# A change to a kernel

A Trainium2 kernel in raw Bass. Each change is traced through the code before it is run; then its result is given, and at the end why.

## The inputs

From the reference program:

~~~python
kernel_name = 'mk_adaln_ffn_d1_seqx_r2_412dc3'
~~~

The reference program's inputs, by name, type and shape:

~~~text
x: float32 [32, 128, 512]
itok_B_0_63: int32 [32]
L0_cond_W: float32 [64, 512, 512]
L0_cond_b: float32 [64, 512]
L0_ffn_w_gate: float32 [1536, 512]
L0_ffn_w_up: float32 [1536, 512]
L0_ffn_w_down: float32 [512, 1536]
~~~

## The kernel

This version passes the check below. Parts that the changes do not touch are left out, as marked.

~~~python
from contextlib import ExitStack
import concourse.bass as bass
from concourse import mybir
B, S, H = 32, 128, 512
CATS = 64
INNER = 1536
BLOCK = 32
P = 128
CHUNK = 512
CHUNKS = B * S // CHUNK
BPC = CHUNK // S
KH = H // P
NT = INNER // P
ROW = NT * CHUNK
PIECE_TILES = 3
PIECE = PIECE_TILES * CHUNK
Q = NT // PIECE_TILES
PIECES = Q * CHUNKS
WCOLS = INNER * H // P
WBLOCKS = WCOLS // BLOCK
TILE_BLOCKS = 512 // BLOCK
SLICES = 3
WSLICES = WCOLS // 512
BANKS = 6
PASS1 = (6, 5, 6, 5, 6, 6, 0, 0)
LEAD = 8
RING = 4
SPILLED = 19
KEPT = PIECES - SPILLED
AHEAD = 6
PASS2 = {5: (0, 0, 3, 4), 6: (4, 4, 4, 4), 7: (4, 4, 1, 0)}
MSLOTS = 4
ACT_MAG = 3
TURNED = 7
FLIP_AT = 2
HALVED = 2
GATE_AT = 6
LOCAL = 4
LOADED = PIECES - LOCAL
UP_SLOTS = (5, 0, 1, 2, 3, 4, 7, 6, 5, 0, 1, 2, 3, 4, 7, 6, 5, 0, 1, 2, 3, 4, 7, 6, 1, 2, 3, 4)
EVEN_AT, ODD_AT = 16, 17
WARM = 12
MAXIMA = [(0, 1), (1, 1)] + [(k, 2) for k in range(2, PIECES - 2, 2)] + [(PIECES - 2, 1), (PIECES - 1, 1)]
ACT_QMAX = 32767.0
W_QMAX = 7.0
TINY = 1e-12
ROUND = 1.5 * 2.0 ** 23
ROUND32 = ROUND * 32
RMAX = bass.bass_isa.ReduceOp.max
def adaln_ffn(nc, x, cats, cond_w, cond_b, w_gate, w_up, w_down, out):
    f32, f16, i16 = mybir.dt.float32, mybir.dt.float16, mybir.dt.int16
    i32, u16, bf16 = mybir.dt.int32, mybir.dt.uint16, mybir.dt.bfloat16
    ALU, ACT, AX = mybir.AluOpType, mybir.ActivationFunctionType, mybir.AxisListType
    gate_dram = nc.dram_tensor("gate_scratch", (PIECES, P, PIECE), f32, kind="Internal").ap()
    up_dram = nc.dram_tensor("up_scratch", (PIECES, P, PIECE), f32, kind="Internal").ap()
    prod_dram = nc.dram_tensor("product_scratch", (SPILLED, P, PIECE), f32, kind="Internal").ap()
    ctx = ExitStack()
    with ctx:
        arena = ctx.enter_context(nc.sbuf_tensor("arena", [P, 207 * 1024], mybir.dt.uint8))
        base = nc.sbuf_base - 207 * 1024
        def place(name, offset, shape, dt):
            return nc.alloc_sbuf_tensor_at(name, [P] + shape, dt, offset=base + offset)
        K = 1024
        wt_gate = place("wt_gate", 0, [2, KH, INNER], f16)
        prod_ring = place("prod_ring", 0, [RING, PIECE], f32)
        prod_kept = place("prod_kept", 24 * K, [KEPT - 2 * RING, PIECE], f32)
        cond_head = place("cond_head", 24 * K, [CHUNKS - 1, KH, CHUNK], f32)
        xq_head = place("xq_head", 24 * K, [CHUNKS - 1, KH, 2, CHUNK], f16)
        bias_rows = place("bias_rows", 80 * K, [H], f32)
        onehot = place("onehot", 82 * K, [B], f32)
        xcode = place("xcode", 84 * K, [KH * CHUNK], i16)
        wd_tile = place("wd_tile", 88 * K, [INNER], f32)
        wq = place("wq", 80 * K, [512], i16)
        ramp = place("ramp", 94 * K, [32], f32)
        ramp_turned = place("ramp_turned", 94 * K + 128, [32], f32)
        spare = place("spare", 95 * K, [CHUNK], f16)
        code = place("code", 80 * K, [2, PIECE], i16)
        sigq = place("sigq", 86 * K, [PIECE], u16)
        cmag = place("cmag", 89 * K, [2, PIECE], i16)
        act_codes = place("act_codes", 0, [PIECES, PIECE], i16)
        wt_up = place("wt_up", 96 * K, [2, KH, INNER], f16)
        wt_down = place("wt_down", 120 * K, [2, NT, H], f16)
        w_ring = place("w_ring", 96 * K, [BPC, KH, H], f32)
        x_ring = place("x_ring", 128 * K, [BPC, H], f32)
        xt = place("xt", 136 * K, [2, KH, S], f32)
        R = 144 * K
        wf = place("wf", R, [WSLICES, 512], f32)
        wparts = place("wparts", R + 24 * K, [TURNED, 2, 512], f16)
        parts_mid = place("parts_mid", 140 * K, [2, 2, 512], f16)
        parts_late = place("parts_late", 88 * K, [WSLICES - TURNED - 2, 2, 512], f16)
        stage = place("stage", R + 36 * K, [2, PIECE_TILES, CHUNK], f32)
        gate_ring = place("gate_ring", R, [RING, PIECE], f32)
        sig = place("sig", R + 24 * K, [2, PIECE], f32)
        back_ring = place("back_ring", R, [AHEAD, PIECE], f32)
        cond_last = place("cond_last", R + 48 * K, [1, KH, CHUNK], f32)
        xq_last = place("xq_last", R + 48 * K, [1, KH, 2, CHUNK], f16)
        up_ring = place("up_ring", R, [AHEAD, PIECE], f32)
        up_extra = place("up_extra", R + 48 * K, [1, PIECE], f32)
        umag = place("umag", 96 * K, [MSLOTS, PIECE], i16)
        junk = place("junk", 108 * K, [2, 2 * PIECE], bf16)
        o_even = place("o_even", 96 * K, [Q, 2, PIECE_TILES, CHUNK], f16)
        o_odd_head = place("o_odd_head", R + 44 * K, [Q // 2, 2, PIECE_TILES, CHUNK], f16)
        o_odd_tail = place("o_odd_tail", 0, [Q // 2, 2, PIECE_TILES, CHUNK], f16)
        gate_odd = place("gate_odd", R, [PIECE], f32)
        ocode = place("ocode", R + 6 * K, [2, PIECE], i16)
        sgn = place("sgn", R + 12 * K, [2, PIECE], i16)
        gate_even = place("gate_even", R + 30 * K, [PIECE], f32)
        x_res = place("x_res", R + 36 * K, [2, H], f32)
        y_out = place("y_out", R + 40 * K, [2, H], f32)
        x_tail = place("x_tail", R + 30 * K, [2, H], f32)
        y_tail = place("y_tail", R, [2, H], f32)
        C = R + 56 * K
        wstep = place("wstep", C, [3, WBLOCKS], f32)
        wrecip = place("wrecip", C + 2304, [3, WBLOCKS], f32)
        ident32 = place("ident32", C + 4608, [P], f32)
        ident16 = place("ident16", C + 5120, [P], f16)
        bias = place("bias", C + 5376, [B, KH], f32)
        cat_f = place("cat_f", C + 5888, [B], f32)
        cat_row = place("cat_row", C + 6016, [B], i32)
        part_f = place("part_f", C + 6176, [1], f32)
        cond_max = place("cond_max", C + 6208, [CHUNKS + 2], f32)
        tile_max = place("tile_max", C + 6272, [2, PIECES + 1], f32)
        p_max = place("p_max", C + 6560, [PIECES], f32)
        o_max = place("o_max", C + 6688, [PIECES], f32)
        NS = 48
        scal = place("scal", C + 6816, [NS], f32)
        cat_id = place("cat_id", C + 7008, [B], i32)
        assert C + 7136 <= 207 * K
        up_early = place("up_early", C, [1, PIECE], f32)
        def cond_chunk_at(i):
            last = isinstance(i, int) and i == CHUNKS - 1
            return cond_last[:, 0:1, :, :] if last else cond_head[:, bass.ds(i, 1), :, :]
        def xq_at(i, part):
            last = isinstance(i, int) and i == CHUNKS - 1
            return xq_last[:, 0:1, :, part, :] if last else xq_head[:, bass.ds(i, 1), :, part, :]
        def parts_at(slot, h):
            if not isinstance(slot, int) or slot < TURNED:
                return wparts[:, bass.ds(slot, 1), h, :].rearrange("p a c -> p (a c)")
            return (parts_mid if slot < TURNED + 2 else parts_late)[:, slot - TURNED
                    if slot < TURNED + 2 else slot - TURNED - 2, h, :]
        def act_piece(n):
            return act_codes[:, bass.ds(n, 1), :].rearrange("p a n -> p (a n)")
        def gate_piece(j):
            return (j + LEAD) % PIECES
        def product_at(j):
            if j >= PIECES - RING:
                return gate_ring[:, j % RING, :]
            return prod_ring[:, j % RING, :] if j < SPILLED + RING else prod_kept[:, j - SPILLED - RING, :]
        def back_slot(k):
            return (k + RING) % AHEAD
        def up_place(p):
            slot = UP_SLOTS[p]
            return up_ring[:, slot, :] if slot < AHEAD else (up_early if slot > AHEAD else up_extra)[:, 0, :]
        def up_before(p):
            return max((i for i in range(p) if UP_SLOTS[i] == UP_SLOTS[p]), default=None)
        def up_count(p):
            return 16 * UP_SLOTS[:p + 1].count(UP_SLOTS[p])
        def max_piece(k):
            return (k + 2) % PIECES
        def used_after(k):
            return next(n + 1 for n, (at, count) in enumerate(MAXIMA) if at <= k < at + count)
        def load_of(k):
            return k if k < LOADED - 2 else k - LOCAL
        def max_of(p):
            return p if p < LOADED - 2 else p + LOCAL
        def up_again(q):
            return up_place(LOADED - 2 + q % 2)
        def gate_again(q):
            return (gate_odd if q % 2 else gate_even)[:, :]
        def o_slot(h, q):
            if h == 0:
                return o_even[:, q, :, :, :]
            return o_odd_head[:, q, :, :, :] if q < Q // 2 else o_odd_tail[:, q - Q // 2, :, :, :]
        def stored(n, side):
            return 16 * (PIECES // 2 * side + Q // 2 * (n // Q) + n % Q // 2 + 1)
        def mag_by_act(j):
            return j % ACT_MAG == 0
        def mags_to(j):
            return sum(mag_by_act(i) == mag_by_act(j) for i in range(j + 1))
        def due(count, at, of):
            return -(-(at + 1) * count // of) + -at * count // of
        names = iter(range(NS))
        def scalar_column():
            n = next(names)
            return scal[:, n:n + 1]
        psum = [ctx.enter_context(nc.psum_tensor(f"bank{n}", [P, CHUNK], f32)) for n in range(6)]
        wt_bank = ctx.enter_context(nc.psum_tensor("wt_bank", [P, 2, KH, P], f16))
        bias_bank = ctx.enter_context(nc.psum_tensor("bias_bank", [P, 512], f32))
        def up_bank(i, n):
            if isinstance(i, int) and i == 2 * CHUNKS - 1 and n >= BANKS:
                return bias_bank[:, :] if n % 2 else wt_bank[:, :, :, :].rearrange("p h k n -> p (h k n)").bitcast(f32)
            return psum[n % BANKS][:, :]
        wt_bank32 = wt_bank[:, :, :, :].rearrange("p h k n -> p (h k n)").bitcast(f32)
        def half_bank(r, m):
            return ((psum[0], psum[2], psum[3], wt_bank32), (psum[1], bias_bank, psum[0], wt_bank32))[r][m]
        def down_bank(h, r):
            if h == 0:
                return psum[r][:, :]
            if r < 2:
                return psum[BPC + r][:, :]
            if r == 2:
                return wt_bank[:, :, :, :].rearrange("p h k n -> p (h k n)").bitcast(f32)
            return bias_bank[:, :]
        TURN_BANKS = (wt_bank, bias_bank, psum[5], psum[4], psum[3], psum[2])
        def turn_bank(n):
            bank = TURN_BANKS[n if n < len(TURN_BANKS) else n % 2]
            if bank is wt_bank:
                return wt_bank[:, :, :, :]
            return bank[:, :].bitcast(f16).rearrange("p (h k n) -> p h k n", h=2, k=KH)
        def sem(name):
            return ctx.enter_context(nc.semaphore(name))
        idx_in, bias_in, wup_in = sem("idx_in"), sem("bias_in"), sem("wup_in")
        wgate_in = [sem(f"wgate_in{m}") for m in range(KH)]
        w_in = [sem(f"w_in{n}") for n in range(BPC)]
        w_head_in = [sem(f"w_head_in{n}") for n in range(HALVED)]
        w_quarter_in = [sem(f"w_quarter_in{n}") for n in range(KH - 1)]
        halves_copied = sem("halves_copied")
        x_in = [sem(f"x_in{n}") for n in range(BPC)]
        ident_made, kx_made, spare_made = sem("ident_made"), sem("kx_made"), sem("spare_made")
        onehot_made, bias_summed, bias_ready = sem("onehot_made"), sem("bias_summed"), sem("bias_ready")
        x_turned, x_copied = sem("x_turned"), sem("x_copied")
        cond_done, cond_copied = sem("cond_done"), sem("cond_copied")
        last_half_done, last_half_copied = sem("last_half_done"), sem("last_half_copied")
        w_rounded, w_stepped = sem("w_rounded"), sem("w_stepped")
        w_high, w_low = sem("w_high"), sem("w_low")
        w_turned, w_copied = sem("w_turned"), sem("w_copied")
        wt_flipped = [sem(f"wt_flipped{n}") for n in range(TURNED, WSLICES)]
        wt_ready = [sem(f"wt_ready{n}") for n in range(SLICES)]
        wscale_ready = sem("wscale_ready")
        wblocks_maxed = sem("wblocks_maxed")
        wdown_tile_in, wdown_maxed = sem("wdown_tile_in"), sem("wdown_maxed")
        wdown_in = [sem(f"wdown_in{m}") for m in range(KH)]
        xcode_made, xhigh_made, xq_ready = sem("xcode_made"), sem("xhigh_made"), sem("xq_ready")
        xcode_scalar = sem("xcode_scalar")
        tile_done, tile_copied, piece_maxed = sem("tile_done"), sem("tile_copied"), sem("piece_maxed")
        part_maxed = sem("part_maxed")
        stage_out = [sem(f"stage_out{n}") for n in range(2)]
        gate_in = [sem(f"gate_in{n}") for n in range(RING)]
        code_made, sig_made, sigq_made = sem("code_made"), sem("sig_made"), sem("sigq_made")
        neg_made, mag_vector, mag_scalar = sem("neg_made"), sem("mag_vector"), sem("mag_scalar")
        product_made = sem("product_made")
        product_out = [sem(f"product_out{n}") for n in range(RING)]
        back_in = [sem(f"back_in{n}") for n in range(AHEAD)]
        act_made = sem("act_made")
        up_in = [sem(f"up_in{n}") for n in range(AHEAD + 2)]
        umag_made, max_used = sem("umag_made"), sem("max_used")
        up_again_in = [sem(f"up_again_in{n}") for n in range(2)]
        gate_again_in = [sem(f"gate_again_in{n}") for n in range(2)]
        sgn_made, signed_made = sem("sgn_made"), sem("signed_made")
        ucode_made, prod_used = sem("ucode_made"), sem("prod_used")
        ocode_made, ohigh_made, o_ready = sem("ocode_made"), sem("ohigh_made"), sem("o_ready")
        xres_in = [sem(f"xres_in{n}") for n in range(2)]
        y_out_done = [sem(f"y_out_done{n}") for n in range(2)]
        xtail_in, ytail_made = sem("xtail_in"), sem("ytail_made")
        ytail_out = [sem(f"ytail_out{n}") for n in range(3)]
        left_done, right_done = sem("left_done"), sem("right_done")
        ky_made = sem("ky_made")
        out_done, y_made, piece_used = sem("out_done"), sem("y_made"), sem("piece_used")
        third_signed, third_coded = sem("third_signed"), sem("third_coded")
        third_high, third_ready = sem("third_high"), sem("third_ready")
        head_signs, head_codes = sem("head_signs"), sem("head_codes")
        half_coded, half_high, half_ready = sem("half_coded"), sem("half_high"), sem("half_ready")
        part_max, all_max = sem("part_max"), sem("all_max")
        scalar_step, scale_ready = sem("scalar_step"), sem("scale_ready")
        pm = [scalar_column() for _ in range(8)]
        am = [scalar_column() for _ in range(8)]
        (WG, COND, WU, WD, GATE, ACTV, UP, PROD) = range(8)
        w_mul = [scalar_column() for _ in range(3)]
        w_div = [scalar_column() for _ in range(3)]
        s_x, k_x = scalar_column(), scalar_column()
        s_g, k_g, s_u, k_u = (scalar_column() for _ in range(4))
        c_p, s_p, k_p = (scalar_column() for _ in range(3))
        c_o, s_o, k_o, k_y = (scalar_column() for _ in range(4))
        tmp = [scalar_column() for _ in range(3)]
        least, capped = scalar_column(), scalar_column()
        R_X, R_GATE, R_ACT, R_UP, R_PROD = 1, 2, 3, 4, 5
        x_flat = x
        wg_view = w_gate.rearrange("(n p) h -> p n h", p=P)
        wu_view = w_up.rearrange("(n p) h -> p n h", p=P)
        wd_view = w_down.rearrange("(m p) i -> p m i", p=P)
        wf_down = wf[:, :, :].rearrange("p (m j) c -> p m (j c)", m=KH)
        def piece_rows(dram, n):
            return dram[bass.ds(n, 1), :, :].rearrange("a p n -> (a p) n")
        def held(eng, value):
            if not isinstance(value, int):
                eng.compute_val(value)
            return value
        block = ctx.enter_context(nc.Block())
        @block.sync
        def _(sp):
            def load_x_batch(i, r, first):
                b = BPC * i + r
                if not first:
                    turned = held(sp, b - BPC + 1)
                    sp.wait_ge(idx_in, 16)
                    sp.wait_ge(x_turned, turned)
                sp.dma_start(x_ring[:, r, :],
                             x_flat[bass.ds(b, 1), :, :].rearrange("a s d -> (a s) d")).then_inc(x_in[r], 16)
            def load_w_batch(i, r, first):
                b = BPC * i + r
                cat = sp.value_load(cat_id[0:1, bass.ds(b, 1)], min_val=0, max_val=CATS - 1)
                sp.wait_ge(idx_in, 16)
                if not first:
                    sp.wait_ge(cond_done, b - BPC + 1)
                rows = cond_w[bass.ds(cat, 1), :, :].rearrange("a (p k) h -> p (a k) h", k=KH)
                if first and r == 0:
                    for k in range(KH):
                        sp.dma_start(w_ring[:, r, k:k + 1, :], rows[:, k:k + 1, :])\
                            .then_inc(w_quarter_in[k] if k < KH - 1 else w_in[r], 16)
                        if k == 1:
                            load_x_batch(0, 1, True)
                elif first and r < HALVED:
                    sp.dma_start(w_ring[:, r, 0:KH // 2, :], rows[:, 0:KH // 2, :]).then_inc(w_head_in[r], 16)
                    sp.dma_start(w_ring[:, r, KH // 2:KH, :], rows[:, KH // 2:KH, :]).then_inc(w_in[r], 16)
                else:
                    sp.dma_start(w_ring[:, r, :, :], rows).then_inc(w_in[r], 16)
            sp.dma_start(cat_id[0:1, :], cats.rearrange("(a n) -> a n", a=1)).then_inc(idx_in, 16)
            load_x_batch(0, 0, True)
            sp.wait_ge(idx_in, 16)
            for r in range(BPC):
                load_w_batch(0, r, True)
                if 1 <= r < BPC - 1:
                    load_x_batch(0, r + 1, True)
            def load_chunk(i):
                for r in range(BPC):
                    load_x_batch(i, r, False)
                    load_w_batch(i, r, False)
                    if isinstance(i, int) and 0 <= BPC * i + r - GATE_AT < WSLICES:
                        n = BPC * i + r - GATE_AT
                        sp.dma_start(wf[:, n, :], wg_view[:, n, :]).then_inc(wgate_in[n // SLICES], 16)
            for i in range(1, 5):
                load_chunk(i)
            with sp.Fori(5, CHUNKS) as i:
                load_chunk(i)
            sp.wait_ge(w_low, WSLICES)
            sp.dma_start(wf[:, :, :], wu_view).then_inc(wup_in, 16)
            for flipped in wt_flipped[2:]:
                sp.wait_ge(flipped, 32)
            with sp.Fori(0, KH) as m:
                sp.wait_ge(idx_in, 16)
                sp.wait_ge(wdown_maxed, m + 1)
                sp.dma_start(wd_tile[:, :], wd_view[:, bass.ds(m, 1), :].rearrange("p a i -> p (a i)"))\
                    .then_inc(wdown_tile_in, 16)
            sp.wait_ge(w_low, 2 * WSLICES)
            for m in range(KH):
                sp.dma_start(wf_down[:, m, :], wd_view[:, m, :]).then_inc(wdown_in[m], 16)
            def load_gate(j):
                n = gate_piece(j)
                sp.wait_ge(stage_out[n % Q % 2], stored(n, 0))
                sp.dma_start(gate_ring[:, j % RING, :], piece_rows(gate_dram, n)).then_inc(gate_in[j % RING], 16)
            def store_product(j):
                sp.wait_ge(product_made, j + 1)
                sp.dma_start(piece_rows(prod_dram, j), prod_ring[:, j % RING, :]).then_inc(product_out[j % RING], 16)
            sp.wait_ge(w_low, 3 * WSLICES)
            for w_slot in range(SLICES):
                sp.wait_ge(wt_ready[w_slot], 64 * KH)
            for j in range(RING):
                load_gate(j)
            for j in range(PIECES - RING):
                sp.wait_ge(code_made, j + 1)
                load_gate(j + RING)
                if 1 <= j <= SPILLED:
                    store_product(j - 1)
            for k in range(SPILLED):
                sp.wait_ge(product_out[k % RING], 16 * (k // RING) + 16)
                if k < AHEAD - RING:
                    sp.wait_ge(sigq_made, PIECES - AHEAD + RING + k + 1)
                else:
                    sp.wait_ge(act_made, KEPT + k - AHEAD + 1)
                sp.dma_start(back_ring[:, back_slot(k), :], piece_rows(prod_dram, k)).then_inc(back_in[back_slot(k)], 16)
            def load_up(p):
                n, before = max_piece(max_of(p)), up_before(p)
                if p < AHEAD:
                    sp.wait_ge(act_made, PIECES - AHEAD + p + 1)
                elif before is not None:
                    sp.wait_ge(umag_made, max_of(before) + 1)
                elif UP_SLOTS[p] == AHEAD:
                    sp.wait_ge(tile_done, 2 * NT * CHUNKS)
                sp.wait_ge(stage_out[n % Q % 2], stored(n, 1))
                sp.dma_start(up_place(p), piece_rows(up_dram, n)).then_inc(up_in[UP_SLOTS[p]], 16)
            def load_gate_again(n, q):
                sp.dma_start(gate_again(q), piece_rows(gate_dram, n)).then_inc(gate_again_in[q % 2], 16)
            def load_again(n, q):
                sp.dma_start(up_again(q), piece_rows(up_dram, n)).then_inc(up_again_in[q % 2], 16)
                load_gate_again(n, q)
            def load_x(b, r):
                sp.dma_start(x_res[:, r % 2, :], x_flat[bass.ds(b, 1), :, :].rearrange("a s d -> (a s) d"))\
                    .then_inc(xres_in[r % 2], 16)
            for p in range(LOADED - 2):
                load_up(p)
            for q, at in ((0, EVEN_AT), (1, ODD_AT)):
                sp.wait_ge(umag_made, max_of(at) + 1)
                load_gate_again(q, q)
                load_up(LOADED - 2 + q)
            sp.wait_ge(tile_copied, 2 * NT * CHUNKS)
            for q in range(2):
                sp.dma_start(piece_rows(up_dram, PIECES - 2 + q), stage[:, q, :, :].rearrange("p t c -> p (t c)"))\
                    .then_inc(stage_out[q], 16)
            for q in range(2):
                sp.wait_ge(stage_out[q], 16 * PIECES)
            sp.wait_ge(umag_made, PIECES - 2)
            for q in range(2):
                load_x(q, q)
            for n in range(Q + 1):
                sp.wait_ge(umag_made, PIECES - 1 if n == 0 else PIECES)
                sp.wait_ge(ucode_made, n + 1)
                sp.wait_ge(sgn_made, n + 1)
                load_again(n + 2, n)
            for n in range(Q + 1, 2 * Q + 1):
                sp.wait_ge(ucode_made, n + 1)
                sp.wait_ge(sgn_made, n + 1)
                load_again(n + 2, n)
            def finish_chunk(i, pairs_left, last):
                for r in range(BPC // 2 if last else BPC):
                    if r < pairs_left:
                        used = held(sp, Q * i + 2 * Q + r + 2)
                        sp.wait_ge(idx_in, 16)
                        sp.wait_ge(ucode_made, used)
                        sp.wait_ge(sgn_made, used)
                        load_again(Q * i + 2 * Q + r + 3, r + 1)
                    made = held(sp, BPC * i + r + 1)
                    sp.wait_ge(idx_in, 16)
                    sp.wait_ge(y_made, made)
                    sp.dma_start(out[bass.ds(BPC * i + r, 1), :, :].rearrange("a s h -> (a s) h"),
                                 y_out[:, r % 2, :]).then_inc(y_out_done[r % 2], 16)
                    if not last:
                        load_x(BPC * i + r + 2, r)
            with sp.Fori(0, CHUNKS - 3) as i:
                finish_chunk(i, BPC, False)
            finish_chunk(CHUNKS - 3, 1, False)
            finish_chunk(CHUNKS - 2, 0, False)
            sp.wait_ge(sgn_made, PIECES - 1)
            sp.dma_start(x_tail[:, :, :], x_flat[B - 2:B, :, :].rearrange("a s d -> s a d")).then_inc(xtail_in, 16)
            finish_chunk(CHUNKS - 1, 0, True)
            for n, (b, cols) in enumerate(((B - 2, slice(0, H)), (B - 1, slice(0, H // 2)), (B - 1, slice(H // 2, H)))):
                sp.wait_ge(ytail_made, n + 1)
                sp.dma_start(out[b, :, cols], y_tail[:, b - B + 2, cols]).then_inc(ytail_out[n], 16)
# ... lines 438 to 442 left out
        def _(pool):
            def over_partitions(which):
                pool.wait_ge(part_max, which + 1)
                nc.gpsimd.partition_all_reduce(am[which], pm[which], P, RMAX).then_inc(all_max, 1)
            for which in range(PROD + 1):
                over_partitions(which)
        @block.scalar
        def _(act):
# ... lines 451 to 453 left out
            def copy_xt(i, r, first):
                b = BPC * i + r
                act.wait_ge(x_turned, b + 1)
                if not first or r >= 2:
                    act.wait_ge(cond_done, b - 1)
                nc.scalar.activation(xt[:, r % 2, :, :], psum[4 + r % 2][:, :].rearrange("p (k s) -> p k s", k=KH),
                                     ACT.Copy).then_inc(x_copied, 1)
            def high_part(w, n, slot, used):
                act.wait_ge(w_stepped, WSLICES * w + n + 1)
                if used:
                    act.wait_ge(wt_ready[slot], used)
                nc.scalar.activation(parts_at(slot, 0),
                                     wf[:, bass.ds(n, 1), :].rearrange("p a c -> p (a c)"),
                                     ACT.Copy, scale=w_mul[w]).then_inc(w_high, 1)
            def flip_wt(n):
                act.wait_ge(w_low, n + 1)
                for h in range(2):
                    act.dma_start(wt_gate[:, h, :, n * P:(n + 1) * P], parts_at(n, h), transpose=True)\
                        .then_inc(wt_flipped[n - TURNED], 16)
            def copy_wt(n):
                act.wait_ge(w_turned, n + 1)
                nc.scalar.activation(wt_gate[:, :, :, n * P:(n + 1) * P], turn_bank(n), ACT.Copy).then_inc(w_copied, 1)
            def turn_wt(w, it, j):
                n = WSLICES * w + SLICES * it + j
                act.wait_ge(w_low, n + 1)
                for h in range(2):
                    if w == 1:
                        dst = wt_up[:, h, :, bass.ds((SLICES * it + j) * P, P)]
                    else:
                        dst = wt_down[:, h, 4 * j:4 * j + 4, bass.ds(it * P, P)]
                    act.dma_start(dst, wparts[:, j, h, :], transpose=True).then_inc(wt_ready[j], 16)
            def cond_chunk(i, first, weights=None):
                for r in range(BPC):
                    copy_xt(i, r, first)
                    if weights == 2 and r == 2:
                        act.wait_ge(wscale_ready, 1)
                    if weights is not None and r >= weights:
                        high_part(0, BPC * (i - 4) + r - 2, BPC * (i - 4) + r - 2, 0)
# ... lines 492 to 549 left out
            def gate_code(j):
                act.wait_ge(scale_ready, R_GATE)
                act.wait_ge(gate_in[j % RING], 16 * (j // RING) + 16)
                if j >= 2:
                    act.wait_ge(sig_made, j - 1)
                    act.wait_ge(mag_scalar if mag_by_act(j - 2) else mag_vector, mags_to(j - 2))
                nc.scalar.activation(code[:, j % 2, :], gate_ring[:, j % RING, :], ACT.Copy, scale=k_g)\
                    .then_inc(code_made, 1)
            def sigmoid(j):
                act.wait_ge(code_made, j + 1)
                if j >= 2:
                    act.wait_ge(sigq_made, j - 1)
                nc.scalar.activation(sig[:, j % 2, :], code[:, j % 2, :], ACT.Sigmoid, scale=s_g)\
                    .then_inc(sig_made, 1)
            def code_magnitude(j):
                act.wait_ge(code_made, j + 1)
                if j >= 2:
                    act.wait_ge(product_made, j - 1)
                nc.scalar.activation(cmag[:, j % 2, :], code[:, j % 2, :], ACT.Abs).then_inc(mag_scalar, 1)
# ... lines 569 to 584 left out
            def up_magnitude(k):
                if k >= MSLOTS:
                    act.wait_ge(max_used, used_after(k - MSLOTS))
                if LOADED - 2 <= k < LOADED:
                    for t in range(PIECE_TILES):
                        ins = nc.scalar.activation(umag[:, k % MSLOTS, t * CHUNK:(t + 1) * CHUNK],
                                                   psum[PIECE_TILES * (k - LOADED + 2) + t][:, :], ACT.Abs, scale=k_u)
                    ins.then_inc(umag_made, 1)
# ... lines 593 to 597 left out
                else:
                    p = load_of(k)
                    act.wait_ge(up_in[UP_SLOTS[p]], up_count(p))
                    src = up_place(p)
                nc.scalar.activation(umag[:, k % MSLOTS, :], src, ACT.Abs, scale=k_u).then_inc(umag_made, 1)
            HEAD, TAIL = slice(0, CHUNK), slice(CHUNK, PIECE)
            def first_up_codes(cols, signs, codes):
                nc.scalar.activation(sgn[:, 0, cols], gate_again(0)[:, cols], ACT.Sign).then_inc(signs, 1)
                nc.scalar.activation(ocode[:, 0, cols], up_again(0)[:, cols], ACT.Copy, scale=k_u).then_inc(codes, 1)
# ... lines 607 to 622 left out
            act.wait_ge(gate_again_in[0], 16)
            act.wait_ge(up_in[UP_SLOTS[LOADED - 2]], up_count(LOADED - 2))
            first_up_codes(HEAD, head_signs, head_codes)
            for k in range(PIECES - 2, PIECES):
# ... lines 627 to 633 left out
        def _(pe):
            def spare_matmuls(count):
                for _ in range(count):
                    nc.tensor.matmul(psum[1][:, :], spare[:, 0:P], spare[:, :], start=True, stop=True)
# ... lines 638 to 640 left out
            def turn_x(i, r, first):
                b = BPC * i + r
                pe.wait_ge(x_in[r], 16 * i + 16)
                if not first or r >= 2:
                    pe.wait_ge(x_copied, b - 1)
                by_part = x_ring[:, r, :].rearrange("s (p k) -> s k p", k=KH)
                for k in range(KH):
                    mm = nc.tensor.transpose(psum[4 + r % 2][:, k * S:(k + 1) * S], by_part[:, k, :], ident32[:, :])
                mm.then_inc(x_turned, 1)
# ... lines 650 to 684 left out
            def turn_w(n):
                pe.wait_ge(w_low, n + 1)
                if n >= len(TURN_BANKS):
                    pe.wait_ge(w_copied, n - 5 if n < len(TURN_BANKS) + 2 else n - 1)
                elif TURN_BANKS[n] is psum[3]:
                    pe.wait_ge(cond_copied, B)
                elif TURN_BANKS[n] is psum[2]:
                    pe.wait_ge(cond_copied, B - 1)
                elif TURN_BANKS[n] is psum[4] or TURN_BANKS[n] is psum[5]:
                    pe.wait_ge(x_copied, B)
                for h in range(2):
# ... lines 696 to 698 left out
            def sum_bias_and_turn():
                pe.wait_ge(onehot_made, 1)
                for m in range(KH):
                    mm = nc.tensor.matmul(bias_bank[:, m * B:(m + 1) * B], bias_rows[0:CATS, m * P:(m + 1) * P],
                                          onehot[0:CATS, :], start=True, stop=True)
                mm.then_inc(bias_summed, 1)
                turn_x(0, 1, True)
            def first_cond_chunk():
                cond_halves(0, sum_bias_and_turn)
                cond_halves(1, lambda: turn_x(0, 2, True))
                pe.wait_ge(cond_copied, 1)
                cond_matmul(0, 2, True, False, lambda: turn_x(0, 3, True))
                cond_matmul(0, 3, True, False, lambda: turn_x(1, 0, False))
            def cond_chunk(i, first, last):
                for r in range(BPC):
                    if r < BPC - 1:
                        turn_x(i, r + 1, first)
                    elif not last:
                        turn_x(i + 1, 0, False)
                    cond_matmul(i, r, first, last and r == BPC - 1)
# ... lines 719 to 725 left out
            def tile_matmul(i, c, n, wt, first):
                t = NT * i + n
                bank = up_bank(i, n)
                if isinstance(i, int) and i == 2 * CHUNKS - 1 and n >= BANKS:
                    if n >= BANKS + 2:
                        pe.wait_ge(tile_copied, t - 1)
                elif not first or n >= BANKS:
                    pe.wait_ge(tile_copied, t - BANKS + 1)
                for k in range(KH):
# ... lines 735 to 744 left out
            def gate_chunk(i):
                first = isinstance(i, int) and i == 0
                if not first:
                    pe.wait_ge(xq_ready, KH + i)
                for n in range(NT):
                    if first and n < TURNED:
                        pe.wait_ge(w_copied, max(n + 1, len(TURN_BANKS) if n >= 2 else 0))
                    elif first:
                        pe.wait_ge(wt_flipped[n - TURNED], 32)
                    tile_matmul(i, i, n, wt_gate, first)
# ... lines 755 to 768 left out
            def down_tile(h, q, r, t):
                k, bank = PIECE_TILES * q + t, down_bank(h, r)
                o_hi, o_lo = (o_slot(h, q)[:, part, t, r * P:(r + 1) * P] for part in range(2))
                nc.tensor.matmul(bank, o_hi, wt_down[:, 0, k, :], start=(k == 0), stop=False)
                nc.tensor.matmul(bank, o_hi, wt_down[:, 1, k, :], start=False, stop=False)
                return nc.tensor.matmul(bank, o_lo, wt_down[:, 0, k, :], start=False, stop=(k == NT - 1))
            def piece_by_thirds(q):
                def high_products(t, rs):
                    k = PIECE_TILES * q + t
                    for r in rs:
                        o_hi = o_slot(0, q)[:, 0, t, r * P:(r + 1) * P]
                        for part in range(2):
                            nc.tensor.matmul(down_bank(0, r), o_hi, wt_down[:, part, k, :],
                                             start=(k == 0 and part == 0), stop=False)
                def low_products(t, rs):
                    for r in rs:
                        o_lo = o_slot(0, q)[:, 1, t, r * P:(r + 1) * P]
                        mm = nc.tensor.matmul(down_bank(0, r), o_lo, wt_down[:, 0, PIECE_TILES * q + t, :],
                                              start=False, stop=False)
                    return mm
# ... lines 789 to 858 left out
        def _(dve):
            steps = [0]
            def link(ins):
                steps[0] += 1
                ins.then_inc(scalar_step, 1)
                dve.wait_ge(scalar_step, steps[0])
            V = nc.vector
# ... lines 866 to 886 left out
            def weight_steps(w, which):
                link(V.tensor_scalar(wstep[:, w, :], wstep[:, w, :], 1.0 / W_QMAX, TINY, ALU.mult, ALU.max))
                link(V.reciprocal(wrecip[:, w, :], wstep[:, w, :]))
                V.tensor_reduce(pm[which], wstep[:, w, :], AX.X, ALU.max).then_inc(part_max, 1)
# ... lines 891 to 902 left out
            def blocks(a, w, n):
                return a[:, w, bass.ds(n * TILE_BLOCKS, TILE_BLOCKS)].unsqueeze(2).to_broadcast([P, TILE_BLOCKS, BLOCK])
            def quantise_slice(w, n):
                count = WSLICES * w + n + 1
                by_block = wf[:, bass.ds(n, 1), :].rearrange("p a (g e) -> p (a g) e", e=BLOCK)
                if not isinstance(count, int) or count > 1:
                    dve.wait_ge(w_stepped, count - 1)
                codes = wq[:, :].rearrange("p (g e) -> p g e", e=BLOCK)
                V.tensor_tensor(codes, by_block, blocks(wrecip, w, n), ALU.mult).then_inc(w_rounded, 1)
                dve.wait_ge(w_rounded, count)
                V.tensor_tensor(by_block, codes, blocks(wstep, w, n), ALU.mult).then_inc(w_stepped, 1)
            def low_part(w, n, slot):
                dve.wait_ge(w_high, WSLICES * w + n + 1)
                dve.wait_ge(w_stepped, WSLICES * w + n + 1)
                high, low = (parts_at(slot, h) for h in range(2))
                V.scalar_tensor_tensor(out=low, in0=wf[:, bass.ds(n, 1), :].rearrange("p a c -> p (a c)"),
                                       scalar=w_mul[w], in1=high, op0=ALU.mult, op1=ALU.subtract).then_inc(w_low, 1)
# ... lines 920 to 952 left out
            def gate_blocks(m):
                dve.wait_ge(wgate_in[m], 16 * SLICES)
                part = WBLOCKS // KH
                V.tensor_reduce(wstep[:, 0, m * part:(m + 1) * part],
                                wf[:, SLICES * m:SLICES * (m + 1), :].rearrange("p n (g e) -> p (n g) e", e=BLOCK),
                                AX.X, ALU.max, apply_absolute_value=True).then_inc(wblocks_maxed, 1)
            def in_chunk_3(r):
                if r == 1:
                    gate_blocks(2)
                if r == 3:
                    gate_blocks(3)
                    dve.wait_ge(wblocks_maxed, KH)
                    weight_steps(0, WG)
# ... lines 966 to 971 left out
            def last_max(at, cols, ks=slice(0, KH)):
                link(V.tensor_reduce(cond_max[:, at:at + 1], cond_last[:, 0, ks, cols], AX.XY, ALU.max,
                                     apply_absolute_value=True))
# ... lines 975 to 1000 left out
            def split_codes(i, k=None):
                ks = slice(0, KH) if k is None else slice(k, k + 1)
                code = xcode[:, ks.start * CHUNK:ks.stop * CHUNK].rearrange("p (k s) -> p k s", s=CHUNK)
                count = KH + i if k is None else k + 1
                high, low = (xq_at(i, h)[:, :, ks, :].rearrange("p a k s -> p (a k) s") for h in range(2))
                V.tensor_scalar(high, code, ROUND32, ROUND32, ALU.add, ALU.subtract).then_inc(xhigh_made, 1)
                dve.wait_ge(xhigh_made, count)
                V.tensor_tensor(low, code, high, ALU.subtract).then_inc(xq_ready, 1)
                dve.wait_ge(xq_ready, count)
            def x_codes(i):
                whole = cond_chunk_at(i).rearrange("p a k s -> p (a k s)")
                V.tensor_scalar(xcode[:, :], whole, k_x, None, ALU.mult).then_inc(xcode_made, 1)
                dve.wait_ge(xcode_made, i + 1)
                split_codes(i)
            def piece_max(i, q, side):
                dve.wait_ge(tile_copied, NT * (CHUNKS * side + i) + PIECE_TILES * (q + 1))
                V.tensor_reduce(tile_max[:, side, bass.ds(Q * i + q, 1)], stage[:, q % 2, :, :].rearrange("p t c -> p (t c)"),
                                AX.X, ALU.max, apply_absolute_value=True).then_inc(piece_maxed, 1)
# ... lines 1019 to 1029 left out
            def down_blocks(i):
                dve.wait_ge(wdown_tile_in, 16 * i + 16)
                V.tensor_reduce(wstep[:, 2, bass.ds(i * (WBLOCKS // KH), WBLOCKS // KH)],
                                wd_tile[:, :].rearrange("p (g e) -> p g e", e=BLOCK),
                                AX.X, ALU.max, apply_absolute_value=True).then_inc(wdown_maxed, 1)
# ... lines 1035 to 1071 left out
                split_codes(0, k)
            V.tensor_copy(tmp[0], s_x).then_inc(wdown_maxed, 1)
            x_codes(1)
            dve.wait_ge(wup_in, 16)
            link(V.tensor_reduce(wstep[:, 1, :], wf[:, :, :].rearrange("p n (g e) -> p (n g) e", e=BLOCK),
                                 AX.X, ALU.max, apply_absolute_value=True))
            late_chunk(0, 1, WU)
            with dve.Fori(1, 4) as i:
                gate_chunk(i, 1)
            x_codes(5)
            dve.wait_ge(wdown_maxed, KH + 1)
            for m in range(KH):
                dve.wait_ge(wdown_in[m], 16)
            late_chunk(4, 2, WD)
            with dve.Fori(5, CHUNKS - 2) as i:
                gate_chunk(i, 2)
            gate_chunk(CHUNKS - 2, 2)
            gate_chunk(CHUNKS - 1, 2)
            def step_from_max(which, values, unit, step, factor, meanwhile=None):
                V.tensor_reduce(pm[which], values, AX.X, ALU.max).then_inc(part_max, 1)
                if meanwhile:
                    meanwhile()
                dve.wait_ge(all_max, which + 1)
                link(V.tensor_scalar(capped, am[which], least, 1.0 / ACT_QMAX, ALU.max, ALU.mult))
                if which == GATE:
                    link(V.tensor_scalar(step, capped, unit, None, ALU.mult))
                V.reciprocal(factor, capped).then_inc(scale_ready, 1)
                if which in (ACTV, UP):
                    link(V.tensor_scalar(step, capped, unit, None, ALU.mult))
            def least_max(unit):
                link(V.reciprocal(tmp[1], unit))
                link(V.tensor_scalar(least, tmp[1], TINY * ACT_QMAX, None, ALU.mult))
            dve.wait_ge(part_maxed, 1)
            dve.wait_ge(piece_maxed, PIECES)
            link(V.tensor_scalar(tmp[2], s_x, w_div[0], None, ALU.mult))
            least_max(tmp[2])
            steps[0] += 1
            V.tensor_copy(tmp[0], tmp[2]).then_inc(scalar_step, 1)
            dve.wait_ge(scalar_step, steps[0])
            V.tensor_copy(tmp[1], s_x).then_inc(scale_ready, 1)
            step_from_max(GATE, tile_max[:, 0, :], tmp[2], s_g, k_g)
            def code_magnitude(j):
                dve.wait_ge(code_made, j + 1)
                if j >= 2:
                    dve.wait_ge(product_made, j - 1)
                V.tensor_scalar(cmag[:, j % 2, :], code[:, j % 2, :], -1.0, None, ALU.mult).then_inc(neg_made, 1)
                dve.wait_ge(neg_made, mags_to(j))
                V.tensor_tensor(cmag[:, j % 2, :], code[:, j % 2, :], cmag[:, j % 2, :], ALU.max).then_inc(mag_vector, 1)
            def max_step(j):
                dve.wait_ge(sig_made, j + 1)
                if j >= 1:
                    dve.wait_ge(product_made, j)
                V.tensor_scalar(sigq[:, :], sig[:, j % 2, :], 65536.0, 65535.0, ALU.mult, ALU.min)\
                    .then_inc(sigq_made, 1)
                if j + 1 < PIECES and not mag_by_act(j + 1):
                    code_magnitude(j + 1)
                dve.wait_ge(mag_scalar if mag_by_act(j) else mag_vector, mags_to(j))
                dve.wait_ge(sigq_made, j + 1)
                if RING <= j < SPILLED + RING:
                    dve.wait_ge(product_out[j % RING], 16 * (j // RING))
                if SPILLED + RING <= j < PIECES - RING:
                    at = j - SPILLED - RING
                    dve.wait_ge(tile_done, NT * (CHUNKS + -(-(6 * at + 6) // 8)))
                V.tensor_tensor_reduce(product_at(j), cmag[:, j % 2, :], sigq[:, :], 1.0, 0.0, ALU.mult, ALU.max,
                                       p_max[:, j:j + 1]).then_inc(product_made, 1)
            def act_step(m):
                n = gate_piece((SPILLED + m) % PIECES)
                used = -(-(3 * (n + 1) - 24) // 8)
                if used > 0 and 3 * n < 80:
                    dve.wait_ge(tile_done, NT * (CHUNKS + min(used, CHUNKS - 1)))
                if m >= RING:
                    dve.wait_ge(act_made, m - 2)
                if m < KEPT:
                    src = product_at(SPILLED + m)
                else:
                    k = m - KEPT
                    dve.wait_ge(back_in[back_slot(k)], 16 * (k // AHEAD) + 16)
                    src = back_ring[:, back_slot(k), :]
                V.tensor_scalar(act_piece(n), src, k_p, None, ALU.mult).then_inc(act_made, 1)
            j = m = 0
            waiting = 0
            for c in range(CHUNKS):
                for n in range(NT):
                    q = n // PIECE_TILES
                    if n % PIECE_TILES == PIECE_TILES - 1:
                        for _ in range(PASS2[c][q] if c in PASS2 else 0):
                            act_step(m)
                            m += 1
                        if c == CHUNKS - 1 and q == Q - 1:
                            link(V.tensor_scalar(tmp[2], s_x, w_div[1], None, ALU.mult))
                            least_max(tmp[2])
                            last_piece_max(1)
                        else:
                            piece_max(c, q, 1)
                    if waiting:
                        max_step(j)
                        j += 1
                        waiting = 0
                        if j == PIECES:
                            dve.wait_ge(product_made, PIECES)
                            link(V.tensor_scalar(c_p, s_g, 1.0 / 65536.0, None, ALU.mult))
                            least_max(c_p)
                            step_from_max(ACTV, p_max[:, :], c_p, s_p, k_p)
                            dve.wait_ge(scale_ready, R_ACT)
                    if j < PIECES and due(PASS1[c], n, NT):
                        waiting = 1
            assert m == PIECES
            dve.wait_ge(part_maxed, 2)
            dve.wait_ge(piece_maxed, 2 * PIECES)
            step_from_max(UP, tile_max[:, 1, :], tmp[2], s_u, k_u)
            dve.wait_ge(act_made, PIECES)
            def product_max(n, k, count):
                dve.wait_ge(umag_made, k + count)
                if n >= 2:
                    dve.wait_ge(max_used, n - 1)
                at, slot = max_piece(k), k % MSLOTS
                V.tensor_tensor_reduce(junk[:, n % 2, 0:count * PIECE],
                                       act_codes[:, at:at + count, :].rearrange("p a n -> p (a n)"),
                                       umag[:, slot:slot + count, :].rearrange("p a n -> p (a n)"), 1.0, 0.0,
                                       ALU.mult, ALU.max, o_max[:, n:n + 1]).then_inc(max_used, 1)
            link(V.tensor_scalar(c_o, s_p, s_u, None, ALU.mult))
            least_max(c_o)
            for n, (k, count) in enumerate(MAXIMA):
                product_max(n, k, count)
            dve.wait_ge(max_used, len(MAXIMA))
            def signed_up(i, q):
                dve.wait_ge(ucode_made, Q * i + q + 1)
                dve.wait_ge(sgn_made, Q * i + q + 1)
                V.tensor_tensor(ocode[:, q % 2, :], ocode[:, q % 2, :], sgn[:, q % 2, :], ALU.mult).then_inc(signed_made, 1)
            def signed_third(q, t):
                cols, last = slice(t * CHUNK, (t + 1) * CHUNK), t == PIECE_TILES - 1
                dve.wait_ge(head_codes if q == 0 and t == 0 else ucode_made, q + 1)
                dve.wait_ge(head_signs if q == 0 and t == 0 else sgn_made, q + 1)
                V.tensor_tensor(ocode[:, q, cols], ocode[:, q, cols], sgn[:, q, cols], ALU.mult)\
                    .then_inc(signed_made if last else third_signed, 1)
            step_from_max(PROD, o_max[:, 0:len(MAXIMA)], c_o, s_o, k_o, lambda: signed_third(0, 0))
            dve.wait_ge(scale_ready, R_PROD)
            def code_columns(q, t, cols, coded, made_high, ready, count):
                at = slice(t * CHUNK + cols.start, t * CHUNK + cols.stop)
                high, low = (o_slot(0, q)[:, part, t, cols] for part in range(2))
                V.scalar_tensor_tensor(out=ocode[:, q, at], in0=act_codes[:, q, at], scalar=k_o,
                                       in1=ocode[:, q, at], op0=ALU.mult, op1=ALU.mult).then_inc(coded, 1)
                dve.wait_ge(coded, count)
                V.tensor_scalar(high, ocode[:, q, at], ROUND32, ROUND32, ALU.add, ALU.subtract).then_inc(made_high, 1)
                dve.wait_ge(made_high, count)
                V.tensor_tensor(low, ocode[:, q, at], high, ALU.subtract).then_inc(ready, 1)
# ... lines 1218 to 1230 left out
            def product_codes(i, q, h, first, last=False):
# ... lines 1232 to 1237 left out
                if not first and q < Q - 1:
                    dve.wait_ge(piece_used, (Q - 1) * (i - 2) + q + 1)
                elif not first:
                    dve.wait_ge(out_done, BPC * (i - 1))
                V.tensor_scalar(high, ocode[:, q % 2, :], ROUND32, ROUND32, ALU.add, ALU.subtract)\
# ... lines 1243 to 1247 left out
            def finish_tile(i, r, h, first):
                dve.wait_ge(out_done, BPC * i + r + 1)
                dve.wait_ge(xres_in[r % 2], 32 * i + (16 if r < 2 else 32))
                if not first or r >= 2:
                    dve.wait_ge(y_out_done[r % 2], 32 * i + (0 if r < 2 else 16))
                V.scalar_tensor_tensor(out=y_out[:, r % 2, :], in0=down_bank(h, r), scalar=k_y, in1=x_res[:, r % 2, :],
                                       op0=ALU.mult, op1=ALU.add).then_inc(y_made, 1)
# ... lines 1255 to 1267 left out
            def down_pair(pair, first, last):
                for h in range(2):
                    i = 2 * pair + h
                    for q in range(Q):
                        product_codes(i, q, h, False, last and h == 1)
                        finish_tile(i - 2, q, h, first and h == 0)
# ... lines 1274 to 1290 left out
_INS = ['x', 'itok_B_0_63', 'L0_cond_W', 'L0_cond_b', 'L0_ffn_w_gate', 'L0_ffn_w_up', 'L0_ffn_w_down']
_OUTS = [((B, S, H), 'float32')]
def kernel(**inputs):
# ... lines 1294 to 1299 left out
    for name in _INS:
        a = _np.ascontiguousarray(inputs[name])
        arrays[f"in_{name}_dram"] = a
        args.append(nc.dram_tensor(f"in_{name}_dram", a.shape, _mybir.dt.from_np(a.dtype), kind="ExternalInput").ap())
    for i, (shape, dtype) in enumerate(_OUTS):
        dt = _mybir.dt.from_np(_np.dtype(dtype))
        args.append(nc.dram_tensor(f"out_{i}_dram", shape, dt, kind="ExternalOutput").ap())
# ... lines 1307 to 1311 left out
~~~

## The check

Each version is built for the chip and then run in the instruction-level simulator with its race detector on. The run must end, and the outputs must be finite and agree with the reference within bounds. A version can fail by a data race, a semaphore race, a deadlock, NaN or inf, wrong values, a read of memory that it has not written, or a refusal by the build. The simulator fills memory that was never written with NaN and refuses most reads of bytes that still belong to an earlier tile.

## Change 1, to the kernel above

~~~diff
--- before.py
+++ after.py
@@ -23,9 +23,9 @@
 WSLICES = WCOLS // 512
 BANKS = 6
 PASS1 = (6, 5, 6, 5, 6, 6, 0, 0)
-LEAD = 8
+LEAD = 9
 RING = 4
-SPILLED = 19
+SPILLED = 18
 KEPT = PIECES - SPILLED
 AHEAD = 6
 PASS2 = {5: (0, 0, 3, 4), 6: (4, 4, 4, 4), 7: (4, 4, 1, 0)}
@@ -37,10 +37,10 @@
 GATE_AT = 6
 LOCAL = 4
 LOADED = PIECES - LOCAL
-UP_SLOTS = (5, 0, 1, 2, 3, 4, 7, 6, 5, 0, 1, 2, 3, 4, 7, 6, 5, 0, 1, 2, 3, 4, 7, 6, 1, 2, 3, 4)
-EVEN_AT, ODD_AT = 16, 17
+UP_SLOTS = (5, 0, 1, 2, 3, 4, 6, 5, 0, 1, 2, 3, 4, 6, 5, 0, 1, 2, 3, 4, 6, 5, 0, 1, 2, 6, 3, 4)
+EVEN_AT, ODD_AT = 21, 22
 WARM = 12
-MAXIMA = [(0, 1), (1, 1)] + [(k, 2) for k in range(2, PIECES - 2, 2)] + [(PIECES - 2, 1), (PIECES - 1, 1)]
+MAXIMA = [(k, 1) for k in range(MSLOTS)] + [(k, 2) for k in range(MSLOTS, PIECES - 2, 2)] + [(PIECES - 2, 1), (PIECES - 1, 1)]
 ACT_QMAX = 32767.0
 W_QMAX = 7.0
 TINY = 1e-12
@@ -63,7 +63,7 @@
         K = 1024
         wt_gate = place("wt_gate", 0, [2, KH, INNER], f16)
         prod_ring = place("prod_ring", 0, [RING, PIECE], f32)
-        prod_kept = place("prod_kept", 24 * K, [KEPT - 2 * RING, PIECE], f32)
+        prod_kept = place("prod_kept", 24 * K, [KEPT - 2 * RING - 1, PIECE], f32)
         cond_head = place("cond_head", 24 * K, [CHUNKS - 1, KH, CHUNK], f32)
         xq_head = place("xq_head", 24 * K, [CHUNKS - 1, KH, 2, CHUNK], f16)
         bias_rows = place("bias_rows", 80 * K, [H], f32)
@@ -126,7 +126,7 @@
         scal = place("scal", C + 6816, [NS], f32)
         cat_id = place("cat_id", C + 7008, [B], i32)
         assert C + 7136 <= 207 * K
-        up_early = place("up_early", C, [1, PIECE], f32)
+        prod_last = place("prod_last", C, [PIECE], f32)
         def cond_chunk_at(i):
             last = isinstance(i, int) and i == CHUNKS - 1
             return cond_last[:, 0:1, :, :] if last else cond_head[:, bass.ds(i, 1), :, :]
@@ -145,12 +145,14 @@
         def product_at(j):
             if j >= PIECES - RING:
                 return gate_ring[:, j % RING, :]
+            if j == PIECES - RING - 1:
+                return prod_last[:, :]
             return prod_ring[:, j % RING, :] if j < SPILLED + RING else prod_kept[:, j - SPILLED - RING, :]
         def back_slot(k):
             return (k + RING) % AHEAD
         def up_place(p):
             slot = UP_SLOTS[p]
-            return up_ring[:, slot, :] if slot < AHEAD else (up_early if slot > AHEAD else up_extra)[:, 0, :]
+            return up_ring[:, slot, :] if slot < AHEAD else up_extra[:, slot - AHEAD, :]
         def up_before(p):
             return max((i for i in range(p) if UP_SLOTS[i] == UP_SLOTS[p]), default=None)
         def up_count(p):
@@ -242,7 +244,7 @@
         product_out = [sem(f"product_out{n}") for n in range(RING)]
         back_in = [sem(f"back_in{n}") for n in range(AHEAD)]
         act_made = sem("act_made")
-        up_in = [sem(f"up_in{n}") for n in range(AHEAD + 2)]
+        up_in = [sem(f"up_in{n}") for n in range(AHEAD + 1)]
         umag_made, max_used = sem("umag_made"), sem("max_used")
         up_again_in = [sem(f"up_again_in{n}") for n in range(2)]
         gate_again_in = [sem(f"gate_again_in{n}") for n in range(2)]
@@ -374,7 +376,7 @@
                     sp.wait_ge(act_made, PIECES - AHEAD + p + 1)
                 elif before is not None:
                     sp.wait_ge(umag_made, max_of(before) + 1)
-                elif UP_SLOTS[p] == AHEAD:
+                else:
                     sp.wait_ge(tile_done, 2 * NT * CHUNKS)
                 sp.wait_ge(stage_out[n % Q % 2], stored(n, 1))
                 sp.dma_start(up_place(p), piece_rows(up_dram, n)).then_inc(up_in[UP_SLOTS[p]], 16)
@@ -1129,7 +1131,7 @@
                 dve.wait_ge(sigq_made, j + 1)
                 if RING <= j < SPILLED + RING:
                     dve.wait_ge(product_out[j % RING], 16 * (j // RING))
-                if SPILLED + RING <= j < PIECES - RING:
+                if SPILLED + RING <= j < PIECES - RING - 1:
                     at = j - SPILLED - RING
                     dve.wait_ge(tile_done, NT * (CHUNKS + -(-(6 * at + 6) // 8)))
                 V.tensor_tensor_reduce(product_at(j), cmag[:, j % 2, :], sigq[:, :], 1.0, 0.0, ALU.mult, ALU.max,
~~~

### Trace

1. The diff, hunk by hunk.
 - Constants: LEAD 8 to 9 and SPILLED 19 to 18, so KEPT goes from 13 to 14. These steer gate order, product storage, `back_ring` and `act_step`.
 - UP_SLOTS is rewritten without slot 7. EVEN_AT, ODD_AT become 21, 22. MAXIMA becomes four singles, thirteen pairs and two singles.
 - `prod_kept` gets KEPT - 9 = 5 slots, as before.
 - `up_early` at C is replaced by `prod_last` at C.
 - `product_at(27)` becomes `prod_last`, and `up_place` uses only `up_ring` and `up_extra`.
 - `up_in` has 7 semaphores.
 - `load_up`: the tile_done wait covers any first use outside the first six loads.
 - `max_step`: the tile_done wait covers j 22 to 26.

2. Sizes. CHUNKS = 8, Q = 4, PIECES = 32, and PIECE = 1536 elements, or 6144 bytes in f32. `prod_last` spans C to C + 6144. That is exactly the span of `wstep`, `wrecip`, `ident32`, `ident16`, `bias`, `cat_f` and `cat_row` (C + 6016 + 128 = C + 6144). `part_f` at C + 6176 and `scal` at C + 6816 are untouched. No space grows.

3. Is `prod_last` written while its old contents are in use? The write is max_step(27), near the end of up chunk 4. The printed DVE uses of `wstep` and `wrecip` are in quantise_slice, before pass 2 on the same queue, and low_part waits on `w_stepped`. `ident32` and the bias belong to the condition phase, whose results feed every gate tile, and `ident16` to the turning of the gate weights, whose results feed gate tiles too. DVE waited on `dve.wait_ge(piece_maxed, PIECES)` after those tiles. Part of that chain (cond_matmul, add_bias) is left out, but nothing printed contradicts it. The reader is act_step(9), after `dve.wait_ge(product_made, PIECES)`. No fault seen.

4. Products in the ring. j 18 to 21 go to `prod_ring` slots 2, 3, 0, 1. For j = 18 the wait is product_out[2] >= 64, met by stores 2, 6, 10, 14. For j = 21 it is product_out[1] >= 80, met by stores 1, 5, 9, 13, 17. The sync loop stores j - 1 for 1 <= j <= 18, that is 0 to 17. The counts agree. j 22 to 26 use `prod_kept` 0 to 4 with at = 0 to 4, and the last wait is tile_done >= 12 * (8 + 4), which covers the 8 KiB `xq_head` chunks beneath bytes 48K to 54K.

5. Code order. `n = gate_piece((SPILLED + m) % PIECES)` gives (18 + m + 9) % 32 = (27 + m) % 32, the same as 19 + m + 8 before. Does a code overwrite a product not yet read? m = 5 writes n = 0 over `prod_ring` slot 0, read at m = 2. m = 13 writes n = 8 at 24K, over `prod_kept[0]`, read at m = 4. These close, since both are on DVE with `dve.wait_ge(act_made, m - 2)`.

6. Filling `back_ring`. `back_slot(k)` is (k + 4) % 6.
 - k = 0 takes slot 4 after sigq_made >= 31, when `sig[0]` has had its last read (j = 30). k = 1 takes slot 5 after 32.
 - k = 2 takes slot 0 and waits act_made >= 14 + 2 - 6 + 1 = 11, so m = 10, which reads `gate_ring[0]` (j = 28), is done.
 - k = 6 takes slot 4 and waits 15, so m = 14 (k = 0) is done.
 - k = 17 takes slot 3 and waits 26. KEPT keeps these in step.

7. Emptying `back_ring`. act_step reads `back_ring[:, back_slot(k), :]` with k = m - 14. The last six reads are:
 - m = 26, k = 12, slot 4
 - m = 27, k = 13, slot 5
 - m = 28, k = 14, slot 0
 - m = 29, k = 15, slot 1
 - m = 30, k = 16, slot 2
 - m = 31, k = 17, slot 3

 With SPILLED = 19 the same m read k = 13 to 18, slots 5, 0, 1, 2, 3, 4, which is where UP_SLOTS starts.

8. Does load_up still follow that order? `up_ring` and `back_ring` both sit at R with six PIECE slots, so equal slots are equal bytes. For p < 6 the wait is `sp.wait_ge(act_made, PIECES - AHEAD + p + 1)`, that is 27 + p, which says m = 26 + p is complete. The new UP_SLOTS still starts 5, 0, 1, 2, 3, 4.
 - p = 0 waits 27 (m = 26, slot 4 freed) and writes slot 5, which m = 27 has yet to read.
 - p = 1 waits 28 (m = 27, slot 5 freed) and writes slot 0, which m = 28 reads.
 - p = 4 waits 31 and writes slot 3, which m = 31 reads.
 - p = 5 waits 32 and writes slot 4, long free.

 Loads 0 to 4 are each one act_step early.

9. Does another wait order p = 0 after m = 27? The remaining one is `sp.wait_ge(stage_out[n % Q % 2], stored(n, 1))` with n = max_piece(0) = 2. This is the store of up piece 2, from up chunk 0, and says nothing of DVE's reads. Earlier on the sync queue the strongest act_made wait is 26. On the other side, m = 27 waits for act_made >= 25 and `back_in[5]`; it does not wait for `up_in[5]`. Neither order is enforced.

10. Timing by hand. PASS2[7] = (4, 4, 1, 0), and 7 + 16 steps precede chunk 7, so its first group is m = 23 to 26. Then piece_max(7, 0, 1) and the wait for the next three tiles come before m = 27. When m = 26 lifts act_made to 27, the sync queue may issue p = 0 at once, writing up data over the spilled product k = 13. The DMA write and the DVE read of R + 30K to R + 36K are concurrent. The `back_in[5]` wait for load k = 13 is also only on DVE, so that load and p = 0 have no sync-side order; the Trainium skill on DMA says two DMAs on one queue are not ordered without a completion wait.

11. The rest of UP_SLOTS. Slot 6 first appears at p = 6, waiting tile_done >= 192, after the last `xq_last` read. Slot 5's last ordinary use is p = 21, so EVEN_AT = 21 frees `gate_even` (R + 30K). Slot 0's last is p = 22, so ODD_AT = 22 frees `gate_odd`. p = 26 and 27 take slots 3 and 4, whose previous users are 18 and 19. `up_count` and seven semaphores fit slots 0 to 6.

12. MAXIMA. Length is 4 + 13 + 2 = 19, inside `o_max` (32). Pairs start at even k from 4, so umag slots are 0,1 or 2,3. The codes for k = 28 are pieces 30 and 31, and for k = 30 piece 0. No wrap inside a pair. `used_after(k - 4)` finds an entry for every k. This closes.

13. Ranking. The fault is the phase shift between `back_slot` and the unchanged head of UP_SLOTS: taking one spilled piece away moved the freeing order to 4, 5, 0, 1, 2, 3. Loads 0 to 4 write slots that DVE still has to read, with no semaphore between. The wrong codes would follow, but the unordered accesses are met first. The forecast is a data race on `back_ring`/`up_ring` slot 5, between up load 0 and act_step(27).

Verdict before the run: it fails with a data race (chance of passing: 3 in 100).

### Result

The version failed with a data race.

~~~text
RaceCondition: Single-core race (core 0)
WRITE(up_ring_81) without proper synchronization with prior op WRITE(back_ring_78) that updates back_in5 to 48, but this WRITE only waited on back_in5 >= 32. Both are SDMA packets (numbered per (queue, engine) ring, over the whole run, in the order their producers registered them): prior is packets on HWDGE queue of SP (qSPDynamicHW) engines 0,1,2,3,4,5,6,7,8,9,10,11,12,13,14,15 (#153 on engine 0); current is packets on HWDGE queue of SP (qSPDynamicHW) engines 0,1,2,3,4,5,6,7,8,9,10,11,12,13,14,15 (#158 on engine 0): same ring (engine 0), but no packet from #153 up to (not including) #158 carr [cut]
Prior Instruction I-844 :  SP DMACopy wait:S[act_made]>=22 out=[dt.float32@back_ring_78_set+7680:[[9216, 128], [1, 1536]]] in=[dt.float32@product_scratch_set+2555904:[[1536, 128], [1, 1536]]] queue=qSPDynamicHW mode=Copy oob_is_err=True cce_op=AluOpType.bypass single_packet=False ant_dge_precooked=True  update:S[back_in5]+=16
Current Instruction I-859 :  SP DMACopy wait:S[stage_out0]>=288 out=[dt.float32@up_ring_81_set+7680:[[9216, 128], [1, 1536]]] in=[dt.float32@up_scratch_set+393216:[[1536, 128], [1, 1536]]] queue=qSPDynamicHW mode=Copy oob_is_err=True cce_op=AluOpType.bypass single_packet=False ant_dge_precooked=True  update:S[up_in5]+=16
~~~

## Trying a fix

Steps 8 to 10 found this. The prior write, back_in5 to 48 after act_made>=22, is load k = 13; the current one, stage_out0>=288 into up_in5, is up load p = 0. UP_SLOTS must start 4, 5, 0, 1, 2, 3; rotating back_slot instead would break the sig handover.

~~~diff
--- before.py
+++ after.py
@@ -38,5 +38,5 @@
 LOCAL = 4
 LOADED = PIECES - LOCAL
-UP_SLOTS = (5, 0, 1, 2, 3, 4, 6, 5, 0, 1, 2, 3, 4, 6, 5, 0, 1, 2, 3, 4, 6, 5, 0, 1, 2, 6, 3, 4)
+UP_SLOTS = (4, 5, 0, 1, 2, 3, 6, 4, 5, 0, 1, 2, 3, 6, 4, 5, 0, 1, 2, 3, 6, 5, 0, 1, 2, 6, 3, 4)
 EVEN_AT, ODD_AT = 21, 22
 WARM = 12
~~~

Load p < 6 now writes the slot that act_step(26 + p) has just released, and that step had waited for its back_in. The last seven entries stay, so EVEN_AT, ODD_AT and both up_again places still hold; up_before and up_count recompute, and no wait looks ahead of its loads. The main remaining risk is prod_last over the condition-phase constants, whose other users are partly left out, or a fault the first race hid. Chance of passing: 86 in 100.

The patched version passed the check.

The run confirms that the rotated table passes the simulator's check; the patched version was not run on a chip. The patch cures the fault and adds no wait. It gives up a little slack: loads 21 to 24 now reuse the slots of loads 15 to 18, not 14 to 17. "UP_SLOTS must start 4, 5, 0, 1, 2, 3" is too strong: waiting one act_step more in loads 0 to 4 would also order them.

## Why change 1 failed

The deciding rule is from the Trainium skill's page on DMA: one queue does not order two writes, and a wait on the earlier DMA's completion does. Before the change, act_step(26) read k = 13 from slot 5, so the wait of `load_up(0)` for that step carried both the landing and the read. A chip would be harmed too: act_step(27) could read up data as a product.

The trace in hindsight. The forecast of a data race was right. Step 8 decided it, with the freeing order from step 7; steps 9 and 10 found that no other wait orders slot 5.

Step 10 is false in "the wait for the next three tiles come before m = 27". At the second group the loop runs act_step(27) to act_step(30) before `piece_max(7, 1, 1)`, which holds that wait. act_step(27) itself waits for `tile_done` >= 168, the end of up chunk 5, as act_step(26) already did. The window is narrower than step 10 says, but still unordered.

The run reported load k = 13 against up load 0, a pair that step 10 also gives; step 13 names up load 0 against act_step(27), a second unordered pair that the run did not report.

Step 3 rested partly on left-out lines. It is also false that the printed DVE uses of `wstep` and `wrecip` are in quantise_slice alone: `weight_steps`, `gate_blocks`, `down_blocks` and the reduction after `dve.wait_ge(wup_in, 16)` touch one or both too, though all of these also come before pass 2 on the same queue.

The pass of the patched version supports steps 2 to 6, 11 and 12 in the simulator only, and not step 11's previous users of slots 3 and 4, which in the patched table are loads 19 and 14.

To carry over. When a change to a count such as SPILLED shifts which ring slot each step frees, recompute the freeing order and compare it, slot by slot, with every hard-coded table that reuses the same bytes under a plain count wait. Here, with the waits kept, `UP_SLOTS` had to begin with the slot that act_step(26) reads.
